# A change to a kernel

A Trainium2 kernel in Tile for eight cores. Each change is traced through the code before it is run; then its result is given, and at the end why.

## The inputs

From the reference program:

~~~python
kernel_name = 'mk_prb_d1_jaxref_r4_a7c8ca'
~~~

The reference program's inputs, by name, type and shape, before any split over the cores:

~~~text
L0_attn_input_data: bfloat16 [2, 2048, 256]
L0_attn_W1: bfloat16 [256, 256]
L0_attn_bias1: bfloat16 [256]
L0_attn_W2: bfloat16 [256, 256]
L0_attn_bias2: bfloat16 [256]
L0_attn_memory_weights: bfloat16 [41, 256]
L0_ffn_weight: bfloat16 [256, 256]
L0_ffn_alpha: bfloat16 [1]
L0_ffn_bias: bfloat16 [256]
~~~

## The kernel

This version passes the check below.

~~~python
import ml_dtypes
import numpy as np
import concourse.bass as bass
from concourse import mybir
from concourse.libnrt import (
    PhysicalAddress,
    get_dma_mask_from_physical,
    logical_to_physical_core_id,
)
ET = mybir.EngineType
AF = mybir.ActivationFunctionType
ALU = mybir.AluOpType
BF = mybir.dt.bfloat16
F32 = mybir.dt.float32
TOK = 512
T = 2048
D = 256
N = 128
HALO = 39
S0 = N - HALO
S1 = 256 - 2 * S0
WIN = {
    0: (((4, N, "h"), (0, S0, "o")), 0, S0),
    1: (((0, N, "a"), (1, HALO, "b")), S0, S1),
    2: (((1, N, "f"),), S0 + S1, S0),
    3: (((1, N, "h"), (2, S0, "o")), 256, S0),
    4: (((2, N, "a"), (3, HALO, "b")), 256 + S0, S1),
    5: (((3, N, "f"),), 256 + S0 + S1, S0),
}
def _tables():
    tau = np.arange(N)
    k = np.arange(64)
    ang = 2 * np.pi * np.outer(tau, k) / N
    F = np.zeros((N, N))
    F[:, :64] = np.cos(ang)
    F[:, 64:] = -np.sin(ang)
    F[:, 64] = (-1.0) ** tau
    t_out = np.arange(HALO, N)
    ango = 2 * np.pi * np.outer(k, t_out) / N
    G = np.zeros((N, S0))
    G[:64] = 2 / N * np.cos(ango)
    G[64:] = -2 / N * np.sin(ango)
    G[0] = 1 / N
    G[64] = ((-1.0) ** t_out) / N
    GS = np.zeros((N, S0))
    GS[1:64] = G[65:]
    GS[65:] = -G[1:64]
    def rows(lo, src):
        t = np.zeros((N, src.shape[1]))
        t[lo : lo + len(src)] = src
        return t
    j = np.arange(40)
    A = np.concatenate([np.cos(2 * np.pi * np.outer(j, k) / N)] * 2, 1)
    B = np.concatenate([-np.sin(2 * np.pi * np.outer(j, k) / N)] * 2, 1)
    A[:, 64] = (-1.0) ** j
    B[:, 0] = 0
    B[:, 64] = 0
    def chan(f):
        return rows(1, np.concatenate([-f.sum(0)[None], f]))
    vec = np.zeros((N, 3))
    vec[1] = (-40, 1, 0)
    vec[2:42, 0] = 1
    vec[0, 2] = 1
    parts = [
        {"f": F, "id": np.eye(N)},
        {"a": rows(S0 - HALO, F[: N - S0 + HALO]), "b": rows(0, F[N - S0 + HALO :][:HALO]), "fa": chan(A), "fb": chan(B), "vec": vec},
        {"g": G, "gs": GS, "h": rows(S0, F[:HALO]), "o": rows(0, F[HALO:])},
    ]
    rk = np.zeros((8, 10, 2 * N))
    dpad = -F[:HALO].sum(0)
    for r in range(8):
        rk[r, 4 * (r // 4) : 4 * (r // 4) + 4, :N] = 1
        rk[r, 8:10, :N] = 1
        if r % 4 == 0:
            rk[r, 0, N:] = dpad
    bf = ml_dtypes.bfloat16
    where = {}
    tabs = []
    for i, p in enumerate(parts):
        c = 0
        for name, t in p.items():
            where[name] = (i, c, t.shape[1])
            c += t.shape[1]
        tabs.append(np.concatenate(list(p.values()), 1).astype(bf))
    return tabs, where, rk.astype(bf)
def input_shard_spec():
    return {}
def _phys(arm, rank):
    base = arm.logical - arm.logical % 8
    return logical_to_physical_core_id(base + rank, arm.node_id_4, trn_type="TRN2")
def kernel(tc, ins, outs):
    nc = tc.nc
    x = ins["L0_attn_input_data"][:, :, :]
    out = outs[0][:, :, :]
    tabs, where, rk_np = _tables()
    tab_d = [nc.inline_tensor(t, name=f"fsmn_tab{i}") for i, t in enumerate(tabs)]
    rk_d = nc.inline_tensor(rk_np, name="fsmn_rk")
    def halves(ap):
        return ap.rearrange("(n p) f -> p n f", p=128)
    with (
        tc.sbuf_pool(name="sbuf", bufs=1) as pool,
        tc.psum_pool(name="pxh", bufs=1) as pxh,
        tc.psum_pool(name="py", bufs=1) as pyp,
        tc.psum_pool(name="pm", bufs=1) as pmp,
        tc.manual_schedule(engines={ET.PE, ET.Activation, ET.DVE, ET.Pool, ET.SP}),
    ):
        xt = pool.tile([128, 5, D], BF, name="xt")
        tab_s = [pool.tile([128, t.shape[1]], BF, name=f"tab{i}") for i, t in enumerate(tabs)]
        wf = pool.tile([128, 2, D], BF, name="wf")
        w1 = pool.tile([128, 2, D], BF, name="w1")
        w2 = pool.tile([128, 2, D], BF, name="w2")
        mwb = pool.tile([42, D], BF, name="mwb")
        rk = pool.tile([10, 2 * N], BF, name="rk")
        al = pool.tile([1, 1], BF, name="al")
        sall = pool.tile([10, D], BF, name="sall")
        every = pool.tile([128, 8, 4, D], BF, name="every")
        def tab(name, nrow=128, ncol=None):
            i, c, n = where[name]
            return tab_s[i][0:nrow, c : c + (ncol or n)]
        with tc.collective(
            replica_groups=[list(range(8))], shared_outs=[sall[0:8, :], every[:]], sems=9
        ) as cc:
            eps = pool.tile([128, 1], F32, name="eps")
            nc.vector.memset(eps[:], 1e-5)
            oneb = pool.tile([128, D], BF, name="oneb")
            nc.vector.memset(oneb[:], 1.0)
            nc.vector.memset(xt[:, 4, :], 0.0)
            dl = pool.tile([128, 128], F32, name="dl")
            nc.vector.memset(dl[:], 0.7 / (D * D))
            warm = pool.tile([128, 1], F32, name="warm")
            nc.scalar.activation(warm[:], eps[:], AF.Sqrt)
            for arm in tc.SwitchCoreId(engines=[ET.SP], n=256):
                r = arm.logical % 8
                b, base = r // 4, (r % 4) * TOK
                def tiles(lo, hi):
                    return x[b, base + lo * 128 : base + hi * 128, :].rearrange("(n p) f -> p n f", p=128)
                nc.sync.dma_start(out=xt[:, 1:2, :], in_=tiles(1, 2))
                nc.sync.dma_start(out=xt[:, 0:1, :], in_=tiles(0, 1))
                nc.sync.dma_start(out=xt[:, 2:4, :], in_=tiles(2, 4))
                nc.sync.dma_start(out=tab_s[0][:], in_=tab_d[0][:, :])
                nc.sync.dma_start(out=tab_s[1][:], in_=tab_d[1][:, :])
                nc.sync.dma_start(out=w1[:], in_=halves(ins["L0_attn_W1"][:, :]))
                nc.sync.dma_start(out=tab_s[2][:], in_=tab_d[2][:, :])
                if r % 4:
                    nc.sync.dma_start(out=xt[S0:, 4, :], in_=x[b, base - HALO : base, :])
                nc.sync.dma_start(out=wf[:], in_=halves(ins["L0_ffn_weight"][:, :]))
                nc.sync.dma_start(out=w2[:], in_=halves(ins["L0_attn_W2"][:, :]))
                nc.sync.dma_start(out=rk[:], in_=rk_d[r, :, :])
            nc.gpsimd.dma_start(out=mwb[1:42, :], in_=ins["L0_attn_memory_weights"][:, :])
            nc.gpsimd.dma_start(out=mwb[0:1, :], in_=ins["L0_attn_bias1"][None, :])
            nc.gpsimd.dma_start(out=al[:], in_=ins["L0_ffn_alpha"][None, :])
            nc.gpsimd.dma_start(out=sall[8:9, :], in_=ins["L0_attn_bias2"][None, :])
            nc.gpsimd.dma_start(out=sall[9:10, :], in_=ins["L0_ffn_bias"][None, :])
            yp = pyp.tile([128, 2, TOK], F32, name="yp")
            ms = pmp.tile([128, 512], F32, name="ms", tag="b")
            pf = pmp.tile([128, 2, D], F32, name="pf", tag="a")
            mv = pool.tile([128, 5, 2], F32, name="mv")
            rs = pool.tile([128, 5], F32, name="rs")
            nm = pool.tile([128, 5], F32, name="nm")
            st = [pool.tile([128, 6], F32, name=f"st{t}") for t in range(5)]
            xn = [pool.tile([128, D], BF, name=f"xn{t}") for t in range(5)]
            xs = [pool.tile([128, 2, N], BF, name=f"xs{w}") for w in range(6)]
            z = [pool.tile([128, 2, D], BF, name=f"z{w}") for w in range(6)]
            xnT = pool.tile([128, 2, TOK], BF, name="xnT")
            ys = pool.tile([128, 2, TOK], BF, name="ys")
            ab = pool.tile([128, 2, D], F32, name="ab")
            xh, xe, pw, po, ob = {}, {}, {}, {}, {}
            xslots = pxh.tile([128, 6, 2, N], F32, name="xslots")
            pslots = pxh.tile([128, 2, D], F32, name="pslots")
            used = [0]
            def xslot():
                used[0] += 1
                return xslots[:, (used[0] - 1) % 6, :, :]
            def dummy(n):
                for _ in range(n):
                    nc.tensor.matmul(yp[:, 0, 0:D], oneb[:, 0:128], oneb[:], start=True, stop=True)
            def bn(t):
                nc.vector.bn_stats(st[t][:], xt[:, t, :])
            def ag(t):
                nc.vector.bn_aggr(mv[:, t, :], st[t][:])
            def sqrt(a, b):
                nc.scalar.activation(rs[:, a:b], mv[:, a:b, 1], AF.Sqrt, bias=eps[:])
            def recip(a, b):
                nc.vector.reciprocal(rs[:, a:b], rs[:, a:b])
            def neg_mean(t):
                nc.vector.scalar_tensor_tensor(
                    nm[:, t : t + 1], mv[:, t, 0:1], -1.0, rs[:, t : t + 1], ALU.mult, ALU.mult
                )
            def norm(t, eng):
                if eng is nc.scalar:
                    nc.scalar.activation(
                        xn[t][:], xt[:, t, :], AF.Identity, bias=nm[:, t : t + 1], scale=rs[:, t : t + 1]
                    )
                else:
                    eng.tensor_scalar(
                        xn[t][:], xt[:, t, :], mv[:, t, 0:1], rs[:, t : t + 1], ALU.subtract, ALU.mult
                    )
            def X(w):
                pieces, _, _ = WIN[w]
                xh[w] = xslot()
                for c in range(2):
                    for i, (t, nrow, name) in enumerate(pieces):
                        nc.tensor.matmul(
                            xh[w][:, c, :],
                            xn[t][0:nrow, c * 128 : (c + 1) * 128],
                            tab(name, nrow),
                            start=(i == 0),
                            stop=(i == len(pieces) - 1),
                        )
            def E(t):
                xe[t] = xslot()
                for c in range(2):
                    nc.tensor.matmul(
                        xe[t][:, c, :], xn[t][:, c * 128 : (c + 1) * 128], tab("id"), start=True, stop=True
                    )
            def evx(w):
                nc.scalar.activation(xs[w][:], xh[w], AF.Copy)
            def eve(t):
                nc.scalar.activation(xnT[:, :, t * 128 : (t + 1) * 128], xe[t], AF.Copy)
            def P(w):
                pw[w] = pslots[:, w % 2, :]
                for c in range(2):
                    nc.tensor.matmul(
                        pw[w], xs[w][:, c, :], w1[:, c, :], start=(c == 0), stop=(c == 1 and w > 0)
                    )
                if w == 0:
                    nc.tensor.matmul(pw[w], rk[0:1, N:], mwb[0:1, :], start=False, stop=True)
            def Z(w):
                nc.vector.tensor_tensor(
                    z[w][:], pw[w][:, None, :].broadcast_to([128, 2, D]), ab[:], ALU.mult
                )
            def Y(w):
                _, t0, nj = WIN[w]
                for c in range(2):
                    for a, g in enumerate(("g", "gs")):
                        nc.tensor.matmul(
                            yp[:, c, t0 : t0 + nj],
                            z[w][:, a, c * 128 : (c + 1) * 128],
                            tab(g, 128, nj),
                            start=(a == 0),
                            stop=(a == 1),
                        )
            def evy(w):
                _, t0, nj = WIN[w]
                nc.scalar.activation(ys[:, :, t0 : t0 + nj], yp[:, :, t0 : t0 + nj], AF.Copy)
            dummy(16)
            bn(1)
            ag(1)
            sqrt(1, 2)
            bn(0)
            recip(1, 2)
            ag(0)
            neg_mean(1)
            sqrt(0, 1)
            norm(1, nc.scalar)
            bn(2)
            bn(3)
            recip(0, 1)
            ag(2)
            ag(3)
            sqrt(2, 4)
            norm(0, nc.vector)
            X(2)
            evx(2)
            recip(2, 4)
            for k, cf in enumerate(("fa", "fb")):
                nc.tensor.matmul(pf[:, k, :], tab(cf, 42), mwb[:], start=True, stop=True)
            nc.scalar.activation(ab[:], pf[:], AF.Copy)
            for c in range(2):
                nc.tensor.matmul(
                    ms[:, 2 + 3 * c : 5 + 3 * c],
                    mwb[:, c * 128 : (c + 1) * 128],
                    tab("vec", 42),
                    start=True,
                    stop=True,
                )
            norm(2, nc.vector)
            norm(3, nc.vector)
            E(1)
            P(2)
            X(1)
            eve(1)
            evx(1)
            for c in range(2):
                for t in (1, 0, 2, 3):
                    nc.tensor.matmul(
                        ms[:, 16 + c : 17 + c],
                        xn[t][:, c * 128 : (c + 1) * 128],
                        oneb[:, 0:1],
                        start=(t == 1),
                        stop=(t == 3),
                    )
            vec = pool.tile([128, 8], F32, name="vec")
            nc.vector.tensor_copy(vec[:, 2:8], ms[:, 2:8])
            vv = vec[:, 2:8].rearrange("p (c k) -> p c k", k=3)
            mw0 = vv[:, :, 1]
            bn(4)
            scol = pool.tile([128, 2], BF, name="scol")
            nc.vector.tensor_copy(scol[:], ms[:, 16:18])
            E(0)
            X(3)
            for c in range(2):
                for k in range(2):
                    nc.tensor.matmul(
                        ms[:, 18 + c : 19 + c],
                        w1[:, k, c * 128 : (c + 1) * 128],
                        scol[:, k : k + 1],
                        start=(k == 0),
                        stop=(k == 1),
                    )
            ag(4)
            ub = pool.tile([128, 2], F32, name="ub")
            ubb = pool.tile([128, 2], BF, name="ubb")
            nc.vector.scalar_tensor_tensor(ub[:], mw0, float(T), vv[:, :, 0], ALU.mult, ALU.add)
            vb = pool.tile([128, 2], BF, name="vb")
            nc.vector.tensor_tensor(vb[:], ms[:, 18:20], mw0, ALU.mult)
            nc.vector.scalar_tensor_tensor(ubb[:], ub[:], 0.25, vv[:, :, 2], ALU.mult, ALU.mult)
            sqrt(4, 5)
            P(1)
            for c in range(2):
                nc.tensor.matmul(ms[0:1, D:], vb[:, c : c + 1], w2[:, c, :], start=(c == 0), stop=False)
            for c in range(2):
                nc.tensor.matmul(ms[0:1, D:], ubb[:, c : c + 1], w2[:, c, :], start=False, stop=(c == 1))
            srow = pool.tile([1, D], BF, name="srow")
            nc.scalar.activation(srow[:], ms[0:1, D:], AF.Copy)
            inc = cc.remote_dma_broadcast_einops(
                sall[0:8, :], srow[:], remote_sem=cc.sems[0], repeat="R p f -> S (R p) f"
            )
            cc.wait_inc(cc.sems[0], inc, acquire=[sall[0:8, :]])
            Z(2)
            recip(4, 5)
            wabs = pool.tile([128, 2, D], BF, name="wabs")
            wsum = pool.tile([128, 1], F32, name="wsum")
            nc.scalar.activation(wabs[:], wf[:], AF.Abs, accum_out=wsum[:])
            nc.tensor.matmul(ms[:, 0:1], dl[:], wsum[:], start=True, stop=True)
            nc.tensor.matmul(ms[:, 1:2], oneb[0:1, 0:128], al[:], start=True, stop=True)
            norm(4, nc.gpsimd)
            evx(3)
            eve(0)
            Z(1)
            neg = pool.tile([128, 2], F32, name="neg")
            nc.vector.tensor_scalar(neg[:], ms[:, 0:2], -1.0, None, ALU.mult)
            pos = pool.tile([128, 1], F32, name="pos")
            nc.vector.tensor_copy(pos[:], ms[:, 0:1])
            t1 = pool.tile([128, 2, D], BF, name="t1")
            t2 = pool.tile([128, 2, D], BF, name="t2")
            nc.vector.tensor_scalar(t1[:], wf[:], pos[:], -1.0, ALU.is_gt, ALU.mult)
            nc.vector.tensor_scalar(t2[:], wf[:], neg[:, 0:1], None, ALU.is_lt)
            Y(2)
            E(2)
            X(4)
            P(3)
            evx(4)
            evy(2)
            eve(2)
            Y(1)
            pt = pmp.tile([128, 2, D], F32, name="pt", tag="a")
            for ic in range(2):
                for oc in range(2):
                    for k, t in enumerate((t1, t2)):
                        nc.tensor.matmul(
                            pt[:, ic, oc * 128 : (oc + 1) * 128],
                            t[:, oc, ic * 128 : (ic + 1) * 128],
                            tab("id"),
                            start=(k == 0),
                            stop=(k == 1),
                        )
            wt = pool.tile([128, 2, D], BF, name="wt")
            Z(3)
            nc.scalar.activation(wt[:], pt[:], AF.Copy, scale=neg[:, 1:2])
            evy(1)
            P(4)
            E(3)
            X(5)
            evx(5)
            eve(3)
            def out_a(b):
                if b in (1, 3):
                    po[b] = pmp.tile([128, 2, D], F32, name="po", tag="ab"[b // 2])
                    po[(b + 1) % 4] = po[b]
                p = po[b][:, b % 2, :]
                tb = slice(b * 128, (b + 1) * 128)
                for c in range(2):
                    nc.tensor.matmul(p, xnT[:, c, tb], wt[:, c, :], start=(c == 0), stop=False)
                nc.tensor.matmul(p, tab("id"), xt[:, b, :], start=False, stop=False)
            def out_b(b, eng):
                p = po[b][:, b % 2, :]
                tb = slice(b * 128, (b + 1) * 128)
                for c in range(2):
                    nc.tensor.matmul(p, ys[:, c, tb], w2[:, c, :], start=False, stop=False)
                nc.tensor.matmul(p, rk[:, 0:N], sall[:], start=False, stop=True)
                o = pool.tile([128, D], BF, name=f"o{b}")
                if eng is nc.scalar:
                    nc.scalar.activation(o[:], p, AF.Copy)
                else:
                    eng.tensor_copy(o[:], p)
                ob[b] = o
            out_a(1)
            Z(4)
            Y(3)
            P(5)
            evy(3)
            out_b(1, nc.scalar)
            Z(5)
            out_a(2)
            Y(4)
            X(0)
            evx(0)
            evy(4)
            P(0)
            out_b(2, nc.scalar)
            Z(0)
            out_a(3)
            Y(5)
            evy(5)
            out_b(3, nc.vector)
            out_a(0)
            Y(0)
            evy(0)
            out_b(0, nc.scalar)
            order = (1, 2, 3, 0)
            orows = out.rearrange("a t f -> (a t) f").rearrange("(r b p) f -> b p r f", r=8, b=4)
            for arm in tc.SwitchCoreId(engines=[ET.Pool, ET.SP], n=256):
                r = arm.logical % 8
                dst = _phys(arm, 0)
                if r:
                    mask = get_dma_mask_from_physical(_phys(arm, r), dst)
                    for b in order:
                        cc.remote_dma(
                            every[:, r, b, :],
                            ob[b][:],
                            remote_sem=cc.sems[1 + 2 * b + (r >= 4)],
                            pid=PhysicalAddress.from_phys(dst).pnc,
                            routing_id=arm.pa.rid,
                            dma_engine_mask=mask,
                        )
                else:
                    cc.wait_entry_barrier(synchronizes=[every[:]])
                    for b in order:
                        nc.sync.dma_start(out=orows[b, :, 0, :], in_=ob[b][:])
                        for far, (lo, hi) in enumerate(((1, 4), (4, 8))):
                            n = sum(
                                bin(get_dma_mask_from_physical(_phys(arm, s), dst)).count("1")
                                for s in range(lo, hi)
                            )
                            cc.wait_inc(cc.sems[1 + 2 * b + far], n, acquire=[every[:, lo:hi, b, :]])
                            nc.sync.dma_start(out=orows[b, :, lo:hi, :], in_=every[:, lo:hi, b, :])
~~~

## The check

Each version is built for the chip and then run in the instruction-level simulator with its race detector on. The run must end, and the outputs must be finite and agree with the reference within bounds. A version can fail by a data race, a semaphore race, a deadlock, NaN or inf, wrong values, a read of memory that it has not written, or a refusal by the build. The simulator fills memory that was never written with NaN and refuses most reads of bytes that still belong to an earlier tile. Tile gives a tile its slot at its first write; tiles of one tag take their slots in the order in which the code first writes them, while other ready work may be reordered; a deadlock over slots is found when the kernel is built. The race detector takes semaphore waits and drains, with what follows from them, as order. Queue order serves between TensorE's matmuls and transposes, except in the row-tile case below; on another engine it does not order a compute instruction's write after an earlier compute instruction's read, whatever the distance. It also counts as data races, when nothing orders them, two engines on one PSUM bank and 32-partition quadrant, reads included; two matmuls from different row tiles of one tiling mode into one bank and quadrant; and two Pool instructions in which different Q7 cores both read or both write the same 16 partitions, the cores being counted from each operand's start partition. A wait on an engine's compute instruction covers its earlier compute instructions. Most reads of SBUF or PSUM bytes last written under another tensor's name are refused, padding included.

## Change 1, to the kernel above

~~~diff
--- before.py
+++ after.py
@@ -99,8 +99,9 @@
         return ap.rearrange("(n p) f -> p n f", p=128)
     with (
         tc.sbuf_pool(name="sbuf", bufs=1) as pool,
-        tc.psum_pool(name="pxh", bufs=1) as pxh,
-        tc.psum_pool(name="py", bufs=1) as pyp,
+        tc.psum_pool(name="pxh", bufs=2) as pxh,
+        tc.psum_pool(name="pp", bufs=2) as ppp,
+        tc.psum_pool(name="py", bufs=2) as pyp,
         tc.psum_pool(name="pm", bufs=1) as pmp,
         tc.manual_schedule(engines={ET.PE, ET.Activation, ET.DVE, ET.Pool, ET.SP}),
     ):
@@ -139,19 +140,18 @@
                 nc.sync.dma_start(out=xt[:, 2:4, :], in_=tiles(2, 4))
                 nc.sync.dma_start(out=tab_s[0][:], in_=tab_d[0][:, :])
                 nc.sync.dma_start(out=tab_s[1][:], in_=tab_d[1][:, :])
+                nc.sync.dma_start(out=wf[:], in_=halves(ins["L0_ffn_weight"][:, :]))
                 nc.sync.dma_start(out=w1[:], in_=halves(ins["L0_attn_W1"][:, :]))
                 nc.sync.dma_start(out=tab_s[2][:], in_=tab_d[2][:, :])
+                nc.sync.dma_start(out=w2[:], in_=halves(ins["L0_attn_W2"][:, :]))
                 if r % 4:
                     nc.sync.dma_start(out=xt[S0:, 4, :], in_=x[b, base - HALO : base, :])
-                nc.sync.dma_start(out=wf[:], in_=halves(ins["L0_ffn_weight"][:, :]))
-                nc.sync.dma_start(out=w2[:], in_=halves(ins["L0_attn_W2"][:, :]))
                 nc.sync.dma_start(out=rk[:], in_=rk_d[r, :, :])
             nc.gpsimd.dma_start(out=mwb[1:42, :], in_=ins["L0_attn_memory_weights"][:, :])
             nc.gpsimd.dma_start(out=mwb[0:1, :], in_=ins["L0_attn_bias1"][None, :])
             nc.gpsimd.dma_start(out=al[:], in_=ins["L0_ffn_alpha"][None, :])
             nc.gpsimd.dma_start(out=sall[8:9, :], in_=ins["L0_attn_bias2"][None, :])
             nc.gpsimd.dma_start(out=sall[9:10, :], in_=ins["L0_ffn_bias"][None, :])
-            yp = pyp.tile([128, 2, TOK], F32, name="yp")
             ms = pmp.tile([128, 512], F32, name="ms", tag="b")
             pf = pmp.tile([128, 2, D], F32, name="pf", tag="a")
             mv = pool.tile([128, 5, 2], F32, name="mv")
@@ -164,16 +164,11 @@
             xnT = pool.tile([128, 2, TOK], BF, name="xnT")
             ys = pool.tile([128, 2, TOK], BF, name="ys")
             ab = pool.tile([128, 2, D], F32, name="ab")
-            xh, xe, pw, po, ob = {}, {}, {}, {}, {}
-            xslots = pxh.tile([128, 6, 2, N], F32, name="xslots")
-            pslots = pxh.tile([128, 2, D], F32, name="pslots")
-            used = [0]
-            def xslot():
-                used[0] += 1
-                return xslots[:, (used[0] - 1) % 6, :, :]
+            xh, xe, pw, po, ob, yp = {}, {}, {}, {}, {}, {}
+            junk = pyp.tile([128, D], F32, name="junk", tag="y")
             def dummy(n):
                 for _ in range(n):
-                    nc.tensor.matmul(yp[:, 0, 0:D], oneb[:, 0:128], oneb[:], start=True, stop=True)
+                    nc.tensor.matmul(junk[:], oneb[:, 0:128], oneb[:], start=True, stop=True)
             def bn(t):
                 nc.vector.bn_stats(st[t][:], xt[:, t, :])
             def ag(t):
@@ -195,46 +190,50 @@
                     eng.tensor_scalar(
                         xn[t][:], xt[:, t, :], mv[:, t, 0:1], rs[:, t : t + 1], ALU.subtract, ALU.mult
                     )
-            def X(w):
+            def XE(w, t=None):
                 pieces, _, _ = WIN[w]
-                xh[w] = xslot()
+                xh[w] = pxh.tile([128, 2, 2, N], F32, name="xh")
                 for c in range(2):
-                    for i, (t, nrow, name) in enumerate(pieces):
+                    for i, (tt, nrow, name) in enumerate(pieces):
                         nc.tensor.matmul(
-                            xh[w][:, c, :],
-                            xn[t][0:nrow, c * 128 : (c + 1) * 128],
+                            xh[w][:, 0, c, :],
+                            xn[tt][0:nrow, c * 128 : (c + 1) * 128],
                             tab(name, nrow),
                             start=(i == 0),
                             stop=(i == len(pieces) - 1),
                         )
-            def E(t):
-                xe[t] = xslot()
+                if t is not None:
+                    for c in range(2):
+                        nc.tensor.matmul(
+                            xh[w][:, 1, c, :],
+                            xn[t][:, c * 128 : (c + 1) * 128],
+                            tab("id"),
+                            start=True,
+                            stop=True,
+                        )
+            def evx(w):
+                nc.scalar.activation(xs[w][:], xh[w][:, 0, :, :], AF.Copy)
+            def eve(w, t):
+                nc.scalar.activation(xnT[:, :, t * 128 : (t + 1) * 128], xh[w][:, 1, :, :], AF.Copy)
+            def P(w):
+                pw[w] = ppp.tile([128, D], F32, name="pw")
                 for c in range(2):
                     nc.tensor.matmul(
-                        xe[t][:, c, :], xn[t][:, c * 128 : (c + 1) * 128], tab("id"), start=True, stop=True
-                    )
-            def evx(w):
-                nc.scalar.activation(xs[w][:], xh[w], AF.Copy)
-            def eve(t):
-                nc.scalar.activation(xnT[:, :, t * 128 : (t + 1) * 128], xe[t], AF.Copy)
-            def P(w):
-                pw[w] = pslots[:, w % 2, :]
-                for c in range(2):
-                    nc.tensor.matmul(
-                        pw[w], xs[w][:, c, :], w1[:, c, :], start=(c == 0), stop=(c == 1 and w > 0)
+                        pw[w][:], xs[w][:, c, :], w1[:, c, :], start=(c == 0), stop=(c == 1 and w > 0)
                     )
                 if w == 0:
-                    nc.tensor.matmul(pw[w], rk[0:1, N:], mwb[0:1, :], start=False, stop=True)
+                    nc.tensor.matmul(pw[w][:], rk[0:1, N:], mwb[0:1, :], start=False, stop=True)
             def Z(w):
                 nc.vector.tensor_tensor(
                     z[w][:], pw[w][:, None, :].broadcast_to([128, 2, D]), ab[:], ALU.mult
                 )
             def Y(w):
                 _, t0, nj = WIN[w]
+                yp[w] = pyp.tile([128, 2, S0], F32, name="yp", tag="y")
                 for c in range(2):
                     for a, g in enumerate(("g", "gs")):
                         nc.tensor.matmul(
-                            yp[:, c, t0 : t0 + nj],
+                            yp[w][:, c, 0:nj],
                             z[w][:, a, c * 128 : (c + 1) * 128],
                             tab(g, 128, nj),
                             start=(a == 0),
@@ -242,30 +241,47 @@
                         )
             def evy(w):
                 _, t0, nj = WIN[w]
-                nc.scalar.activation(ys[:, :, t0 : t0 + nj], yp[:, :, t0 : t0 + nj], AF.Copy)
+                nc.scalar.activation(ys[:, :, t0 : t0 + nj], yp[w][:, :, 0:nj], AF.Copy)
+            def out_a(b):
+                po[b] = pmp.tile([128, D], F32, name="po", tag={1: "b", 2: "a", 3: "b", 0: "a"}[b])
+                tb = slice(b * 128, (b + 1) * 128)
+                for c in range(2):
+                    nc.tensor.matmul(po[b][:], xnT[:, c, tb], wt[:, c, :], start=(c == 0), stop=False)
+                nc.tensor.matmul(po[b][:], tab("id"), xt[:, b, :], start=False, stop=False)
+            def out_b(b):
+                tb = slice(b * 128, (b + 1) * 128)
+                for c in range(2):
+                    nc.tensor.matmul(po[b][:], ys[:, c, tb], w2[:, c, :], start=False, stop=False)
+                nc.tensor.matmul(po[b][:], rk[:, 0:N], sall[:], start=False, stop=True)
+            def evo(b, eng):
+                ob[b] = pool.tile([128, D], BF, name=f"o{b}")
+                if eng is nc.scalar:
+                    nc.scalar.activation(ob[b][:], po[b][:], AF.Copy)
+                else:
+                    eng.tensor_copy(ob[b][:], po[b][:])
             dummy(16)
             bn(1)
+            bn(0)
             ag(1)
-            sqrt(1, 2)
-            bn(0)
-            recip(1, 2)
+            bn(2)
             ag(0)
-            neg_mean(1)
-            sqrt(0, 1)
-            norm(1, nc.scalar)
-            bn(2)
             bn(3)
-            recip(0, 1)
+            sqrt(0, 2)
+            recip(0, 2)
             ag(2)
             ag(3)
+            neg_mean(0)
             sqrt(2, 4)
-            norm(0, nc.vector)
-            X(2)
+            norm(1, nc.vector)
+            norm(0, nc.scalar)
+            recip(2, 4)
+            XE(2, 1)
             evx(2)
-            recip(2, 4)
             for k, cf in enumerate(("fa", "fb")):
                 nc.tensor.matmul(pf[:, k, :], tab(cf, 42), mwb[:], start=True, stop=True)
             nc.scalar.activation(ab[:], pf[:], AF.Copy)
+            norm(2, nc.vector)
+            norm(3, nc.vector)
             for c in range(2):
                 nc.tensor.matmul(
                     ms[:, 2 + 3 * c : 5 + 3 * c],
@@ -274,13 +290,10 @@
                     start=True,
                     stop=True,
                 )
-            norm(2, nc.vector)
-            norm(3, nc.vector)
-            E(1)
+            wabs = pool.tile([128, 2, D], BF, name="wabs")
+            wsum = pool.tile([128, 1], F32, name="wsum")
+            nc.gpsimd.tensor_scalar(wabs[:], wf[:], 0.0, None, ALU.abs_max)
             P(2)
-            X(1)
-            eve(1)
-            evx(1)
             for c in range(2):
                 for t in (1, 0, 2, 3):
                     nc.tensor.matmul(
@@ -290,15 +303,14 @@
                         start=(t == 1),
                         stop=(t == 3),
                     )
+            eve(2, 1)
+            scol = pool.tile([128, 2], BF, name="scol")
+            nc.vector.tensor_copy(scol[:], ms[:, 16:18])
             vec = pool.tile([128, 8], F32, name="vec")
             nc.vector.tensor_copy(vec[:, 2:8], ms[:, 2:8])
             vv = vec[:, 2:8].rearrange("p (c k) -> p c k", k=3)
             mw0 = vv[:, :, 1]
-            bn(4)
-            scol = pool.tile([128, 2], BF, name="scol")
-            nc.vector.tensor_copy(scol[:], ms[:, 16:18])
-            E(0)
-            X(3)
+            XE(1, 0)
             for c in range(2):
                 for k in range(2):
                     nc.tensor.matmul(
@@ -308,15 +320,23 @@
                         start=(k == 0),
                         stop=(k == 1),
                     )
-            ag(4)
+            evx(1)
             ub = pool.tile([128, 2], F32, name="ub")
             ubb = pool.tile([128, 2], BF, name="ubb")
             nc.vector.scalar_tensor_tensor(ub[:], mw0, float(T), vv[:, :, 0], ALU.mult, ALU.add)
             vb = pool.tile([128, 2], BF, name="vb")
             nc.vector.tensor_tensor(vb[:], ms[:, 18:20], mw0, ALU.mult)
             nc.vector.scalar_tensor_tensor(ubb[:], ub[:], 0.25, vv[:, :, 2], ALU.mult, ALU.mult)
-            sqrt(4, 5)
-            P(1)
+            for k in range(4):
+                nc.tensor.matmul(
+                    ms[:, 20:21],
+                    wabs[:, k // 2, (k % 2) * 128 : (k % 2 + 1) * 128],
+                    oneb[:, 0:1],
+                    start=(k == 0),
+                    stop=(k == 3),
+                )
+            nc.vector.tensor_copy(wsum[:], ms[:, 20:21])
+            Z(2)
             for c in range(2):
                 nc.tensor.matmul(ms[0:1, D:], vb[:, c : c + 1], w2[:, c, :], start=(c == 0), stop=False)
             for c in range(2):
@@ -327,37 +347,26 @@
                 sall[0:8, :], srow[:], remote_sem=cc.sems[0], repeat="R p f -> S (R p) f"
             )
             cc.wait_inc(cc.sems[0], inc, acquire=[sall[0:8, :]])
-            Z(2)
-            recip(4, 5)
-            wabs = pool.tile([128, 2, D], BF, name="wabs")
-            wsum = pool.tile([128, 1], F32, name="wsum")
-            nc.scalar.activation(wabs[:], wf[:], AF.Abs, accum_out=wsum[:])
+            P(1)
             nc.tensor.matmul(ms[:, 0:1], dl[:], wsum[:], start=True, stop=True)
             nc.tensor.matmul(ms[:, 1:2], oneb[0:1, 0:128], al[:], start=True, stop=True)
-            norm(4, nc.gpsimd)
-            evx(3)
-            eve(0)
-            Z(1)
+            eve(1, 0)
             neg = pool.tile([128, 2], F32, name="neg")
             nc.vector.tensor_scalar(neg[:], ms[:, 0:2], -1.0, None, ALU.mult)
             pos = pool.tile([128, 1], F32, name="pos")
             nc.vector.tensor_copy(pos[:], ms[:, 0:1])
             t1 = pool.tile([128, 2, D], BF, name="t1")
             t2 = pool.tile([128, 2, D], BF, name="t2")
+            nc.vector.tensor_scalar(t2[:], wf[:], neg[:, 0:1], None, ALU.is_lt)
             nc.vector.tensor_scalar(t1[:], wf[:], pos[:], -1.0, ALU.is_gt, ALU.mult)
-            nc.vector.tensor_scalar(t2[:], wf[:], neg[:, 0:1], None, ALU.is_lt)
+            Z(1)
+            XE(3, 2)
+            evx(3)
             Y(2)
-            E(2)
-            X(4)
-            P(3)
-            evx(4)
-            evy(2)
-            eve(2)
-            Y(1)
             pt = pmp.tile([128, 2, D], F32, name="pt", tag="a")
             for ic in range(2):
                 for oc in range(2):
-                    for k, t in enumerate((t1, t2)):
+                    for k, t in enumerate((t2, t1)):
                         nc.tensor.matmul(
                             pt[:, ic, oc * 128 : (oc + 1) * 128],
                             t[:, oc, ic * 128 : (ic + 1) * 128],
@@ -366,58 +375,51 @@
                             stop=(k == 1),
                         )
             wt = pool.tile([128, 2, D], BF, name="wt")
+            P(3)
+            evy(2)
+            nc.scalar.activation(wt[:], pt[:], AF.Copy, scale=neg[:, 1:2])
+            bn(4)
             Z(3)
-            nc.scalar.activation(wt[:], pt[:], AF.Copy, scale=neg[:, 1:2])
+            ag(4)
+            sqrt(4, 5)
+            recip(4, 5)
+            norm(4, nc.gpsimd)
+            XE(4, 3)
+            eve(3, 2)
+            evx(4)
+            Y(1)
             evy(1)
             P(4)
-            E(3)
-            X(5)
+            Z(4)
+            eve(4, 3)
+            out_a(1)
+            XE(5)
             evx(5)
-            eve(3)
-            def out_a(b):
-                if b in (1, 3):
-                    po[b] = pmp.tile([128, 2, D], F32, name="po", tag="ab"[b // 2])
-                    po[(b + 1) % 4] = po[b]
-                p = po[b][:, b % 2, :]
-                tb = slice(b * 128, (b + 1) * 128)
-                for c in range(2):
-                    nc.tensor.matmul(p, xnT[:, c, tb], wt[:, c, :], start=(c == 0), stop=False)
-                nc.tensor.matmul(p, tab("id"), xt[:, b, :], start=False, stop=False)
-            def out_b(b, eng):
-                p = po[b][:, b % 2, :]
-                tb = slice(b * 128, (b + 1) * 128)
-                for c in range(2):
-                    nc.tensor.matmul(p, ys[:, c, tb], w2[:, c, :], start=False, stop=False)
-                nc.tensor.matmul(p, rk[:, 0:N], sall[:], start=False, stop=True)
-                o = pool.tile([128, D], BF, name=f"o{b}")
-                if eng is nc.scalar:
-                    nc.scalar.activation(o[:], p, AF.Copy)
-                else:
-                    eng.tensor_copy(o[:], p)
-                ob[b] = o
-            out_a(1)
-            Z(4)
+            out_b(1)
+            evo(1, nc.scalar)
+            P(5)
+            Z(5)
             Y(3)
-            P(5)
             evy(3)
-            out_b(1, nc.scalar)
-            Z(5)
             out_a(2)
+            XE(0)
+            evx(0)
             Y(4)
-            X(0)
-            evx(0)
             evy(4)
             P(0)
-            out_b(2, nc.scalar)
             Z(0)
+            out_b(2)
+            evo(2, nc.scalar)
             out_a(3)
             Y(5)
             evy(5)
-            out_b(3, nc.vector)
+            out_b(3)
+            evo(3, nc.vector)
             out_a(0)
             Y(0)
             evy(0)
-            out_b(0, nc.scalar)
+            out_b(0)
+            evo(0, nc.scalar)
             order = (1, 2, 3, 0)
             orows = out.rearrange("a t f -> (a t) f").rearrange("(r b p) f -> b p r f", r=8, b=4)
             for arm in tc.SwitchCoreId(engines=[ET.Pool, ET.SP], n=256):
~~~

### Trace

**Step 1. The diff, in order.**
- Pools: `pxh` goes to bufs=2; `ppp` is new with bufs=2; `pyp` goes to bufs=2; `pmp` stays at 1.
- SP loads of `wf` and `w2` move earlier.
- `yp`, `xslots` and `pslots` go. `junk` and `yp[w]` share tag `y`; `xh` and `pw` become tiles per call.
- `X` and `E` merge into `XE(w, t)`: X in `[:, 0]`, E in `[:, 1]`.
- `po` becomes one tile per block on tags `b`, `a`, `b`, `a`; `evo` is split from `out_b`.
- Statistics are reordered: `sqrt(0, 2)`, `recip(0, 2)`, `neg_mean(0)`. norm(1) goes to DVE, norm(0) to ScalarE.
- `wabs` is made on Pool with `abs_max`; its sum goes through matmuls into `ms[:, 20:21]`, then to `wsum`.
- `t2` is computed before `t1`. bn(4), norm(4), the windows and the output blocks are resequenced.

**Step 2. PSUM space.** `xh` is 2·2·128·4 = 2048 B, one bank, times 2. `pw` is 1024 B, padded to a bank, times 2. Tag `y` holds 1024 B or 2·89·4 = 712 B, one bank, times 2. Tags `a` and `b` take one bank each. The sum is 2+2+2+2 = 8 banks. The Trainium skill's PSUM page gives 8 per partition, so it fits with none left.

**Step 3. Can a slot wait point forward?**
`xh` order is 2, 1, 3, 4, 5, 0.
- XE(3) needs xh[2]; `evx(2)` and `eve(2, 1)` stand earlier.
- XE(4) needs xh[1]: `evx(1)` and `eve(1, 0)` are earlier.
- XE(5) needs xh[3]: `evx(3)` and `eve(3, 2)` are earlier.
- XE(0) needs xh[4]: `evx(4)` and `eve(4, 3)` are earlier.

`pw` has the same order. P(3) needs Z(2), P(4) needs Z(1), P(5) needs Z(3), P(0) needs Z(4), and each is written before.

**Step 4. Tag `y`.** Junk takes slot 0 and Y(2) slot 1. Y(1) takes junk's slot, whose only accessors are the 16 dummies. Y(3) needs `evy(2)`, Y(4) needs `evy(1)`, Y(5) needs `evy(3)`, Y(0) needs `evy(4)`. All precede their users.

**Step 5. Tags `a` and `b`.** Tag `a`: pf, pt, po[2], po[0]. pf is read by the `ab` copy, pt by `wt` before out_a(2), po[2] by `evo(2, ...)` before out_a(0). Tag `b`: ms, po[1], po[3]. The last reads of ms are `neg` and `pos`, before out_a(1); `evo(1, ...)` precedes out_a(3). With manual order every wait goes backwards in the text, so no cycle forms from slots.

**Step 6. Statistics.** DVE order is bn1, bn0, ag1, bn2, ag0, bn3. `sqrt(0, 2)` reads `mv[:, 0:2, 1]`, both aggregated. `recip(0, 2)` precedes `neg_mean(0)`, which writes `nm[:, 0:1]`. ScalarE norm(0) reads exactly that column. Norm(1) on DVE reads `mv` and `rs`, not `nm[:, 1]`, so the missing neg_mean(1) leaves no unwritten read. recip(2, 4) comes before norm(2) and norm(3).

**Step 7. Do the windows see written inputs?** XE(2,1) reads xn1; XE(1,0) reads xn0 and xn1; XE(3,2) reads xn1 and xn2; XE(4,3) reads xn2 and xn3; XE(5) reads xn3. XE(0) reads xn4 and xn0, and norm(4) follows bn, ag, sqrt, recip of index 4 and precedes XE(0). All are written first.

**Step 8. Accumulation bits.** In an `xh` bank the groups run one after another: two for X, two for E. A start clears bits over the bank, not data, and no earlier group is still open. `yp[w]` is the same with c=0 then c=1. `po[b]` is alone in its bank, so out_a's open group survives XE(5), P(5) and Y(3), which write other banks. In the ms bank, groups 2:8, 16:18, 18:20, 20:21 and `D:` each close before the next begins; the `vb` and `ubb` matmuls are one group. `wsum` is read after k=3, and a later start keeps data anyway.

**Step 9. Bank sharing between engines.** ms has PE writes while DVE copies `scol`, `vec`, `wsum` and ScalarE reads `srow`. They are one tensor, whose same-bank pairs across engines receive dependencies. `xh` is filled by PE, then read by ScalarE only. Different tiles live at the same time occupy different banks. For row tiles, K is 128, 89, 78, 39, 42, 10 or 1, and every operand starts at partition 0; no two different row tiles of one mode write a bank.

**Step 10. The Pool operation.** `nc.gpsimd.tensor_scalar(wabs[:], wf[:], 0.0, None, ALU.abs_max)` has SBUF operands only, so the PSUM ban is not touched. The result is the larger magnitude of w and 0, hence |w|, exact in bf16. The Trainium skill does not say whether Pool takes abs_max; this remains a small build risk. Its neighbours on Pool are DMAs, then the broadcast, then norm(4); norm(4) is over the same start partition, so each core keeps its own partitions in the two computations.

**Step 11. Value of the sum.** The matmul gives Σ_p wabs[p, k//2, (k%2)·128+m] for k=0..3: 4·128·128 = 65536 = D·D elements over m. `tensor_copy(wsum[:], ms[:, 20:21])` keeps fp32, and `dl` (0.7/65536) sums the 128 partials onto every partition. That is the same threshold up to fp32 rounding. Swapping t1 and t2 only swaps two addends.

**Step 12. Output blocks.** S0=89, S1=78. Windows cover 0–88, 89–166, 167–255, 256–344, 345–422, 423–511. Block 1 needs windows 1 and 2, with both evy calls before out_b(1). Block 2 needs 3 and 4: `evy(4)` precedes out_b(2). Block 3 needs 4 and 5; block 0 needs 0 and 1. Both are met. `xnT` blocks 1, 2, 3, 0 come from eve(2,1), eve(3,2), eve(4,3), eve(1,0), each before its out_a. evy reads only `0:nj`, so the unwritten tail of windows 1 and 4 is never read.

**Step 13. Names and remote part.** `wt` is a closure variable assigned before out_a(1) is called. `xe` is unused. `pw[w][:, None, :]` now indexes a tile rather than a slice, an ordinary view. `ob[b]` is filled by evo for all four before the sends; the semaphores and masks are unedited. `sall` is acquired before out_b(1), and every core's srow needs nothing that follows its own wait, so no cross-core cycle appears.

**Step 14. Weighing.** No fault was followed to an end. The riskiest new access is the chain of po[1] over the ms bank, closed by `neg` and `pos` preceding out_a(1); next is the legality of abs_max on Pool, which no printed line settles. The forecast is a pass.

Verdict before the run: it passes the check (chance of passing: 82 in 100).

### Result

The version was refused by the build.

~~~text
AssertionError: tensor_scalar on nc.gpsimd: op0=abs_max and op1=bypass must each be one of bypass, add, subtract, mult, max, min, is_equal, is_gt, is_ge, is_le, is_lt, the Pool engine's TENSOR_SCALAR op set (neuron-cc: NCC_IXCG966 "Instruction engine check failed (Pool)"; a bit-vector op pair is a Vector-engine-only form there, NCC_IBIR766). not_equal and the bit-vector ops run on nc.vector.tensor_scalar; divide, pow, mod and abs_max on neither engine's tensor_scalar
~~~

## Trying a fix

Step 10 flagged this legality as open; the run settles it. The message refuses op0=abs_max with op1=bypass on `nc.gpsimd`. Both come from change 1's line `nc.gpsimd.tensor_scalar(wabs[:], wf[:], 0.0, None, ALU.abs_max)`; bypass, which is in the permitted set, stands for the second op, which the line leaves out. No other printed line uses abs_max, and norm(4) uses permitted subtract and mult. The message also bars abs_max from the Vector form, so changing engine is no cure. A repair has to supply the sum of |w| from permitted ops. Two Pool instructions, max(w, 0) and max(-w, 0), add up to |w|; `wabs` holds both halves, and eight matmuls sum them. This keeps the work on Pool and TensorE, as the change wanted.

~~~diff
--- before.py
+++ after.py
@@ -291,7 +291,8 @@
                     stop=True,
                 )
-            wabs = pool.tile([128, 2, D], BF, name="wabs")
+            wabs = pool.tile([128, 4, D], BF, name="wabs")
             wsum = pool.tile([128, 1], F32, name="wsum")
-            nc.gpsimd.tensor_scalar(wabs[:], wf[:], 0.0, None, ALU.abs_max)
+            nc.gpsimd.tensor_scalar(wabs[:, 0:2, :], wf[:], 0.0, None, ALU.max)
+            nc.gpsimd.tensor_scalar(wabs[:, 2:4, :], wf[:], -1.0, 0.0, ALU.mult, ALU.max)
             P(2)
             for c in range(2):
@@ -328,5 +329,5 @@
             nc.vector.tensor_tensor(vb[:], ms[:, 18:20], mw0, ALU.mult)
             nc.vector.scalar_tensor_tensor(ubb[:], ub[:], 0.25, vv[:, :, 2], ALU.mult, ALU.mult)
-            for k in range(4):
+            for k in range(8):
                 nc.tensor.matmul(
                     ms[:, 20:21],
@@ -334,5 +335,5 @@
                     oneb[:, 0:1],
                     start=(k == 0),
-                    stop=(k == 3),
+                    stop=(k == 7),
                 )
             nc.vector.tensor_copy(wsum[:], ms[:, 20:21])
~~~

Max, mult and bypass all stand in the permitted list. Negation and max are exact in bf16, and indices 0 to 7 cover four rows of two 128-column pieces, so the sum is unchanged but for fp32 rounding. `wabs` grows by 1024 B per partition in SBUF; PSUM stays at eight banks. Both Pool writes start at partition 0 and are disjoint in columns. The remaining risk is a second fault hidden by the early refusal, in the resequenced schedule. Chance of passing: 82 in 100.

The patched version passed the check.

The run confirms that the two Pool forms and the longer sum build and agree with the reference; it was not run on a chip, and no hunk was tested alone. For the check, the patch cures the fault. It gives up 1024 B per partition, one more Pool instruction and four more matmuls. "changing engine is no cure" is too wide: it holds for Vector's tensor_scalar, while the first kernel's `AF.Abs` on ScalarE is another place to mend.

## Why change 1 failed

Each of the two ops of a Pool tensor_scalar has to be in that engine's op set, whatever the operands are. The rule comes from the message alone. Before the change, `nc.scalar.activation(wabs[:], wf[:], AF.Abs, accum_out=wsum[:])` took the absolute value as an activation function on ScalarE, so it never met this rule.

On a chip. The build refuses this version, so no program exists and nothing reaches a chip.

The trace in hindsight. Step 10 reached the right line and asked the right question, but left it open as "a small build risk", and step 14 forecast a pass over it. SBUF operands and a correct result do not show that an op is legal on an engine. The printed code gave a warning: the earlier kernel took the absolute value with an activation, and no line of it uses abs_max, on any engine. That does not prove a refusal, and the exact op set appears only in the message, yet it made this the one instruction with no support, deserving far more weight.

Step 8 counts `2:8`, `16:18` and `18:20` of ms as one group each; each is two column groups, c=0 and c=1, closed in turn, so the conclusion stands. It also says that out_a's open group survives P(5) and Y(3), but both are written after out_b(1) and before out_a(2), when no output group is open. Block 1's group spans only XE(5), block 2's spans XE(0), Y(4) and P(0), block 3's spans Y(5) and block 0's spans Y(0). All of these write other banks, so again the conclusion stands.

Step 9's list of bank readers leaves out the `vb`, `neg` and `pos` reads by DVE; the dependency it names covers them too. Its list of K values wrongly includes 78: that is S1, a count of output columns, and no matmul contracts over 78 rows.

To carry over. When a change moves an elementwise operation to Pool's tensor_scalar, check each ALU op against that engine's op set, not only where the operands lie; abs_max is outside it and a max with 0.0 is inside.
